# A change to a kernel

A Trainium2 kernel in raw Bass. Each change is traced through the code before it is run; then its result is given, and at the end why.

## The inputs

From the reference program:

~~~python
kernel_name = 'mk_perceiver_d1_seqx_r2_522e7c'
~~~

The reference program's inputs, by name, type and shape:

~~~text
x: float32 [1, 256, 512]
ctx_1024: float32 [1, 25088, 512]
L0_xattn_Wq: float32 [512, 512]
L0_xattn_Wk: float32 [512, 512]
L0_xattn_Wv: float32 [512, 512]
L0_xattn_gq: float32 [32]
L0_xattn_bq: float32 [32]
L0_xattn_gk: float32 [32]
L0_xattn_bk: float32 [32]
L0_xattn_Wp: float32 [512, 512]
L0_xattn_bp: float32 [512]
L0_attn_qkv_w: float32 [512, 1536]
L0_attn_qkv_b: float32 [1536]
L0_attn_out_w: float32 [512, 512]
L0_attn_out_b: float32 [512]
L0_ffn_ln_g: float32 [512]
L0_ffn_ln_b: float32 [512]
L0_ffn_router_w: float32 [512, 8]
L0_ffn_up_W: float32 [8, 512, 2048]
L0_ffn_up_b: float32 [8, 2048]
L0_ffn_down_W: float32 [8, 2048, 512]
L0_ffn_down_b: float32 [8, 512]
L0_ffn_spec0_W: float32 [2, 2048, 2048]
L0_ffn_spec0_b: float32 [2, 2048]
L0_ffn_ln0_g: float32 [2, 2048]
L0_ffn_ln0_b: float32 [2, 2048]
L0_ffn_spec1a_W: float32 [2, 2048, 1024]
L0_ffn_spec1a_b: float32 [2, 1024]
L0_ffn_spec1b_W: float32 [2, 1024, 2048]
L0_ffn_spec1b_b: float32 [2, 2048]
L0_ffn_ln1_g: float32 [2, 2048]
L0_ffn_ln1_b: float32 [2, 2048]
L0_ffn_spec2_W: float32 [2, 2048, 2048]
L0_ffn_spec2_b: float32 [2, 2048]
~~~

## The kernel

This version passes the check below. Parts that the changes do not touch are left out, as marked.

~~~python
from contextlib import ExitStack
import concourse.bass as bass
from concourse import mybir
TOK, C, H, D = 256, 512, 16, 32
NK = 25088
P = 128
TT, CT = TOK // P, C // P
KT = NK // P
HG = P // D
NG = H // HG
F, E, HALVES = 2048, 8, 2
FT = F // P
# ... lines 13 to 30 left out
OUT_TILES = {"up0": 16, "up1": 16, "up2": 16, "up3": 16, "spec0": 16, "spec1a": 8, "spec1b": 16,
             "spec2": 16, "down0": 0, "down1": 0, "down2": 0, "down3": 0}
NORMS = ["spec0", "spec1b"]
NORM_OUT = {"spec0": "h1", "spec1b": "h2"}
STEPS = {
# ... lines 36 to 40 left out
NORM_AFTER = {layer: norm for (layer, _), (step, norm) in STEPS.items() if step == "apply"}
def layer_chunks(name, kt):
    return (E // HALVES) if name.startswith("down") else OUT_TILES[name] * kt * P // CHUNK
ROOT_STEPS = 4
ROOT_OPS = 3 + 3 * ROOT_STEPS
CHUNKS = {n: layer_chunks(n, kt) for n, _, kt, *_ in LAYERS}
CHUNKS_HALF = sum(CHUNKS.values())
# ... lines 48 to 55 stand in the diff
    EARLY_BASE[_n] = sum(EARLY[m] for m in EARLY_BASE)
# ... lines 57 to 66 stand in the diff
for _n, _per in (("up_b", 4 * FT), ("spec0_b", FT), ("ln0_g", FT), ("ln0_b", FT), ("spec1a_b", 8),
                 ("spec1b_b", FT), ("ln1_g", FT), ("ln1_b", FT), ("spec2_b", FT)):
    COLS[_n] = (BIAS_COLS, _per)
    BIAS_COLS += 2 * _per
# ... lines 71 to 73 left out
def perceiver_block(nc, a, out, NKT=KT):
    f32, f32r = mybir.dt.float32, mybir.dt.float32r
    ALU, ACT, AX = mybir.AluOpType, mybir.ActivationFunctionType, mybir.AxisListType.X
    nq = (NKT - 4) // UNROLL
    life = ExitStack()
    with life:
        def sb(name, shape, dt=f32, scope=life):
            return scope.enter_context(nc.sbuf_tensor(name, shape, dt))
        def ps(name, shape, scope):
            return scope.enter_context(nc.psum_tensor(name, shape, f32))
        def sem(name):
            return life.enter_context(nc.semaphore(name))
        named = {}
        def once(name):
            if name not in named:
                named[name] = sem(name)
            return named[name]
# ... lines 91 to 93 left out
        wv = sb("wv", [P, CT, C], f32, setup)
        centre = sb("centre", [P, P], f32, setup)
        head_vecs = sb("head_vecs", [P, 4, D], f32, setup)
        x_t = sb("x_t", [P, CT, TOK], f32, setup)
        big = [sb(f"setup_big{i}", [P, TT, C], f32, setup) for i in range(2)]
        q_parts = sb("q_parts", [P, TT, H, 4, D], f32, setup)
# ... lines 100 to 111 left out
        xn = sb("x_norm", [P, TT, C])
        ident = sb("ident", [P, P])
        neg_half = sb("neg_half", [P, 1])
        stat = sb("stat", [P, 4, 32])
# ... lines 116 to 121 left out
        rows = sb("bias_rows", [P, 5, C], f32, early)
# ... lines 123 to 128 left out
        wk_hi = sb("wk_hi", [P, CT, C], f32r, attn)
        wk_lo = sb("wk_lo", [P, CT, C], f32r, attn)
        wv_hi = sb("wv_hi", [P, CT, C], f32r, attn)
        wv_lo = sb("wv_lo", [P, CT, C], f32r, attn)
        q4 = sb("q4", [P, H, TOK], f32r, attn)
# ... lines 134 to 142 left out
        zeros = probs[-1][:, 0:2].rearrange("p h t -> p (h t)")
        ident_r = sb("ident_r", [P, P], f32r, attn)
        psum_a = ExitStack()
        o_ps = ps("o_ps", [P, NG, TOK], psum_a)
        kv_ps = ps("kv_ps", [P, 2, C], psum_a)
        s_ps = ps("s_ps", [P, HG, TOK], psum_a)
        t_ps = ps("t_ps", [P, 2, C], psum_a)
# ... lines 150 to 158 left out
        mid_t = sb("mid_t", [P, CT, TOK], f32, mid)
        causal = sb("causal", [P, TOK + P], f32, mid)
        masked = [sb(f"masked{i}", [P, TOK + P], f32, mid) for i in range(8)]
        norm = sb("lin_norm", [P, CT, TOK], f32, mid)
# ... lines 163 to 166 left out
        po = ps("po", [P, 4, 512], psum_m)
        psum_m.close()
        ffn = ExitStack()
        hid = {n: (sb(f"{n}_hi", [P, FT, TOK], f32r, ffn), sb(f"{n}_lo", [P, FT, TOK], f32r, ffn))
               for n in ("h1", "h2")}
        pre = sb("pre", [P, FT, TOK], f32, ffn)
        stage = [sb(f"stage{i}", [P, TOK], f32, ffn) for i in range(4)]
        sq = [sb(f"sq{i}", [P, 4, TOK], f32, ffn) for i in range(2)]
# ... lines 175 to 180 stand in the diff
        rt = sb("router_tmp", [P, 8, TT, E], f32, ffn)
        lower = sb("lower", [P, E, E], f32, ffn)
        psum_f = ExitStack()
        y_ps = ps("y_ps", [P, TT, C], psum_f)
        f_ps = ps("f_ps", [P, 4, 512], psum_f)
        m_ps = ps("m_ps", [P, 2, 512], psum_f)
        psum_f.close()
        ffn.close()
        def as_rows(t):
# ... lines 190 to 195 stand in the diff
        k_sq_made, k_sum_made = sem("k_sq_made"), sem("k_sum_made")
        k_kept = sem("k_kept")
        k_var_made, k_dev_made = sem("k_var_made"), sem("k_dev_made")
        k_normed, k_hi_made, k_split = sem("k_normed"), sem("k_hi_made"), sem("k_split")
        t_made = sem("t_made")
        kt_even_made, kt_odd_made = sem("kt_even_made"), sem("kt_odd_made")
        s_made, probs_made, av_made = sem("s_made"), sem("probs_made"), sem("av_made")
        v_copied = sem("v_copied")
        w_in = [sem(f"w_in{i}") for i in range(RAW)]
# ... lines 205 to 211 stand in the diff
        sq_made, sq_summed, var_made = sem("sq_made"), sem("sq_summed"), sem("var_made")
        root_step, scaled = sem("root_step"), sem("scaled")
        applied = sem("applied")
        done = sem("done")
        def wait(eng, s, v):
            if not isinstance(v, int) or v > 0:
                eng.wait_ge(s, v)
        def n_of(it, r, per=1, more=0):
# ... lines 220 to 224 left out
        def at(half, per_half, q, per_q, more):
            v = half * per_half + more
            return v if isinstance(q, int) and q == 0 else v + q * per_q
        def one(t, i):
            return t[:, i] if isinstance(i, int) else t[:, bass.ds(i, 1)].rearrange("p o t -> p (o t)")
        def per_row(ap2, n):
            return ap2.unsqueeze(2).to_broadcast([ap2.shape[0], ap2.shape[1], n])
        def repeat(ap2, n):
            return ap2.unsqueeze(1).to_broadcast([ap2.shape[0], n, ap2.shape[1]])
# ... lines 234 to 242 left out
        def _(sp):
            for name, dst in (("x", x), ("wq", wq), ("wk", wk), ("wv", wv), ("head_vecs", head_vecs)):
                sp.dma_start(dst[:], a[name]).then_inc(once(name + "_in"), 16)
            def load_ctx(it, r):
                wait(sp, ctx_lo_made, n_of(it, r, 1, -3))
# ... lines 248 to 255 left out
            for name, dst in (("bias_rows", rows), ("out_w", out_w), ("ln_rows", lnv),
                              ("router_w", router_w), ("down_b", down_b), ("bias_cols", vec)):
                sp.dma_start(dst[:], a[name]).then_inc(once(name + "_in"), 16)
            sp.wait_ge(once("q4_made"), NG)
            for name, dst in (("wp", wp), ("qkv_w", qkv_w)):
                sp.dma_start(dst[:], a[name]).then_inc(once(name + "_in"), 16)
# ... lines 262 to 269 left out
            for i in range(4):
                sp.wait_ge(w_lo_made, HALVES * CHUNKS_HALF + (i - RAW + 1))
                sp.sem_inc(w_in[i % RAW], 16)
# ... lines 273 to 276 left out
        def _(pool):
            g = nc.gpsimd
            own, count = sem("pool_own"), [0]
            def link(ins):
                count[0] += 1
                ins.then_inc(own, 1)
                pool.wait_ge(own, count[0])
            def deviations(n, tag):
                pool.wait_ge(once(tag + "_var"), 1)
                g.tensor_tensor(stat[:, 2, 0:n], stat[:, 3, 0:n], neg_half[:].to_broadcast([P, n]),
                                ALU.pow).then_inc(once(tag + "_dev"), 1)
# ... lines 288 to 296 left out
            link(g.affine_select(out=c3, in_=c3, compare_op=ALU.is_ge, fill=0.0, base=D - 1,
                                 pattern=[[D, HG], [0, D]], channel_multiplier=-1))
            g.tensor_tensor(centre[:], centre[:], ident[:], ALU.add).then_inc(once("consts"), 1)
            for i in range(2):
                link(g.memset(k_hl[i][:].bitcast(f32), 0.0))
# ... lines 302 to 311 stand in the diff
                g.tensor_tensor(ctx_lo[r % 2][:], raw[r % 4][:], ctx_hi[r % 2][:].bitcast(f32),
                                ALU.subtract).then_inc(ctx_lo_made, 1)
            def deviation(it, r):
                pool.wait_ge(k_sum_made, n_of(it, r, 1, 1))
                g.tensor_tensor(k_var[:, 1], k_var[:, 0], k_eps[:].to_broadcast([P, H]), ALU.add)\
                    .then_inc(k_var_made, 1)
                pool.wait_ge(k_var_made, n_of(it, r, 1, 1))
                wait(pool, k_normed, n_of(it, r))
                g.tensor_tensor(k_var[:, 2], k_var[:, 1], neg_half[:].to_broadcast([P, H]), ALU.pow)\
                    .then_inc(k_dev_made, 1)
            def step(it, r, last=False):
                if not last:
# ... lines 324 to 336 stand in the diff
                link(g.affine_select(out=causal[:, first:first + n], in_=causal[:, first:first + n],
                                     compare_op=ALU.is_ge, fill=0.0, base=0, pattern=[[1, n]],
                                     channel_multiplier=-1))
            g.memset(ones[:], 1.0).then_inc(once("mid_consts"), 1)
            deviations(TT, "x1")
            pool.wait_ge(once("x1n_made"), TT)
            g.tensor_tensor(x[:], x[:], repeat(rows[:, 1], TT), ALU.add).then_inc(once("x1_offset"), 1)
# ... lines 344 to 351 left out
            pool.sem_inc(h_made, 4)
            def low_tiles(half, dst, base):
                def make(q):
                    for i in range(4):
                        pool.wait_ge(h_hi_made, at(half, TILES_HALF, q, 4, base + i + 1))
# ... lines 357 to 360 left out
            with pool.Fori(0, HALVES) as half:
                for name, kind, kt, src, dst, e, last in LAYERS:
# ... lines 363 to 366 left out
                    if name in NORM_AFTER:
                        norm = NORM_AFTER[name]
# ... lines 369 to 372 left out
        def _(act):
            s = nc.scalar
            def sigmoid(it, r, grp):
                act.wait_ge(s_made, n_of(it, r, NG, grp + 1))
                act.wait_ge(av_made, n_of(it, r, NG, grp + 1))
                s.activation(probs[grp][:], s_ps[:], ACT.Sigmoid).then_inc(probs_made, 1)
            def copy_turned(it, r, grp):
                act.wait_ge(t_made, n_of(it, r, NG, grp + 1))
                wait(act, s_made, n_of(it, r, NG, grp - 3))
# ... lines 382 to 384 left out
            def square(it, r):
                act.wait_ge(k_made, n_of(it, r, 1, 1))
                wait(act, k_sum_made, n_of(it, r))
# ... lines 388 to 392 left out
            def step(it, r, keys=True):
                if not (is_first(it, r, 0) or is_first(it, r, 1)):
                    sigmoid(it, r - 2, 2)
                    copy_turned(it, r - 2, 3)
                    sigmoid(it, r - 2, 3)
                if not is_first(it, r, 0):
                    copy_turned(it, r - 1, 0)
                if keys:
                    square(it, r)
                if not is_first(it, r, 0):
                    sigmoid(it, r - 1, 0)
                    copy_turned(it, r - 1, 1)
                    sigmoid(it, r - 1, 1)
                    copy_turned(it, r - 1, 2)
# ... lines 407 to 419 left out
            def high(half, q, base, i):
# ... lines 421 to 434 left out
            def column(key, half, q, per_q, more):
                first, per = COLS[key]
                i = at(half, per, q, per_q, first + more)
                return vec[:, i:i + 1] if isinstance(i, int) else vec[:, bass.ds(i, 1)]
            with act.Fori(0, HALVES) as half:
                for name, kind, kt, src, dst, e, last in LAYERS:
                    per = OUT_TILES[name] // layer_chunks(name, kt)
                    for q in quads(act, name, kt):
                        for i in range(4):
                            for j in range(per):
# ... lines 445 to 453 left out
                                if kind == "gelu":
                                    act.wait_ge(h_made, at(half, TILES_HALF, q, 4 * per,
# ... lines 456 to 462 left out
                    step, norm = STEPS.get((name, "end"), (None, None))
                    if step == "squares":
                        k0 = NORMS.index(norm)
                        for k in range(4):
                            act.wait_ge(centred, half * 8 + (4 * k0 + k + 1))
                            if k >= 2:
                                act.wait_ge(sq_summed, half * 8 + (4 * k0 + k - 1))
                            s.activation(sq[k % 2][:], pre[:, 4 * k:4 * k + 4], ACT.Square)\
                                .then_inc(sq_made, 1)
                    if step == "apply":
                        k0 = NORMS.index(norm)
                        with act.Fori(0, 4) as q:
                            act.wait_ge(scaled, at(half, 8, q, 1, 4 * k0 + 1))
                            for i in range(4):
                                act.wait_ge(h_made, at(half, TILES_HALF, q, 4, STAGE_BASE[norm] + i + 1))
# ... lines 478 to 483 left out
        def _(dve):
            v = nc.vector
            own, count = sem("dve_own"), [0]
            def link(ins):
                count[0] += 1
                ins.then_inc(own, 1)
                dve.wait_ge(own, count[0])
                return ins
            def low(half, q, base, i):
                dve.wait_ge(w_hi_made, at(half, CHUNKS_HALF, q, 4, base + i + 1))
                v.tensor_tensor(w_lo[i][:], w_raw[i % RAW][:], w_hi[i][:].bitcast(f32), ALU.subtract)\
                    .then_inc(w_lo_made, 1)
            def row_stats(src, tag):
# ... lines 497 to 499 left out
                v.tensor_scalar(stat[:, 3, 0:TT], row_mean[:, :, 1], 1e-5, None, ALU.add)\
                    .then_inc(once(tag + "_var"), 1)
                dve.wait_ge(once(tag + "_dev"), 1)
            def layernorm_rows(dst, src, tag):
                row_stats(src, tag)
# ... lines 505 to 561 stand in the diff
                else:
                    dve.wait_ge(raw_in[r % 4], it * 16 + 16 * (r // 4 + 1))
                wait(dve, v_made, n_of(it, r, 1, -1))
                v.tensor_copy(ctx_hi[r % 2][:], raw[r % 4][:]).then_inc(ctx_hi_made, 1)
            def copy_turned(it, r, grp):
                dve.wait_ge(t_made, n_of(it, r, NG, grp + 1))
                wait(dve, s_made, n_of(it, r, NG, grp - 3))
# ... lines 569 to 571 left out
            def copy_values(it, r):
                dve.wait_ge(v_made, n_of(it, r, 1, 1))
                wait(dve, av_made, n_of(it, r, NG))
                v.tensor_copy(v_sb[r % 2][:], kv_ps[:, 1]).then_inc(v_copied, 1)
            def sum_squares(it, r):
                dve.wait_ge(k_sq_made, n_of(it, r, 1, 1))
                v.tensor_reduce(k_var[:, 0], k_sq[:], AX, ALU.add).then_inc(k_sum_made, 1)
# ... lines 579 to 583 left out
            def split_keys(it, r):
                dve.wait_ge(k_normed, n_of(it, r, 1, 1))
                hi, lo = (k_hl[r % 2][:, :, i, 0:D - 1] for i in range(2))
                wait(dve, t_made, n_of(it, r, NG, -NG))
                v.tensor_copy(hi, k_n[:]).then_inc(k_hi_made, 1)
                dve.wait_ge(k_hi_made, n_of(it, r, 1, 1))
                v.tensor_tensor(lo, k_n[:], hi.bitcast(f32), ALU.subtract).then_inc(k_split, 1)
            def step(it, r, keys=True, more=True):
                if not is_first(it, r, 0):
                    normalise(it, r - 1)
                    split_keys(it, r - 1)
                if not (is_first(it, r, 0) or is_first(it, r, 1)):
                    copy_turned(it, r - 2, 3)
                if not is_first(it, r, 0):
                    copy_values(it, r - 1)
                if more:
                    high_part(it, r + 1)
                if not is_first(it, r, 0):
                    copy_turned(it, r - 1, 0)
                if keys:
                    sum_squares(it, r)
# ... lines 605 to 612 stand in the diff
                    step(it, r)
            step(nq, 2)
            step(nq, 3, more=False)
            step(nq, 4, keys=False, more=False)
            copy_turned(nq, 3, 3)
            dve.wait_ge(av_made, NG * (NKT + 1))
            v.tensor_copy(o_t[:, 0:2], o_ps[:, 0:2]).then_inc(once("attention_done"), 1)
            dve.wait_ge(once("x_offset"), 1)
# ... lines 621 to 624 left out
            for i in range(TT):
                dve.wait_ge(once("x1n_turned"), i + 1)
                v.tensor_copy(mid_t[:, :, i * P:(i + 1) * P],
                              po[:, i].rearrange("p (c t) -> p c t", c=CT)).then_inc(once("x1_t_made"), 1)
            low(0, 0, 0, 0)
            low(0, 0, 0, 1)
            for i in range(TT):
# ... lines 632 to 634 left out
                dve.sem_inc(once("qkv_copied"), 1)
# ... lines 636 to 641 left out
            for i in range(TT):
                dve.wait_ge(once("qk_turned"), i + 1)
                for k in range(2):
                    v.tensor_copy(qk_t[:, k, :, i * P:(i + 1) * P],
                                  po[:, 2 * i + k].rearrange("p (g t) -> p g t", g=NG))\
                        .then_inc(once("qk_t_made"), 1)
            dve.wait_ge(once("mid_consts"), 1)
            for h in range(H):
                dve.wait_ge(once("lin_scores"), h + 1)
# ... lines 651 to 663 stand in the diff
            dve.wait_ge(once("x1_offset"), 1)
            for i in range(TT):
                dve.wait_ge(once("self_made"), i + 1)
                v.tensor_tensor(x[:, i], x[:, i], pm[:, 2 + i], ALU.add).then_inc(once("x2_made"), 1)
# ... lines 668 to 672 left out
            for i in range(TT):
                link(v.scalar_tensor_tensor(nx[:, i], xn[:, i], row_mean[:, i, 0:1], lnv[:, 0],
                                            ALU.subtract, ALU.mult))
                v.scalar_tensor_tensor(nx[:, i], nx[:, i], stat[:, 2, i:i + 1], lnv[:, 1],
                                       ALU.mult, ALU.add).then_inc(once("nx_made"), 1)
            for i in range(TT):
                dve.wait_ge(once("nx_turned"), i + 1)
                v.tensor_copy(nx_t[:, :, i * P:(i + 1) * P],
                              f_ps[:, i].rearrange("p (c t) -> p c t", c=CT)).then_inc(once("nx_t_made"), 1)
            dve.wait_ge(once("nx_t_made"), TT)
            link(v.tensor_copy(hid["xn"][0][:], nx_t))
            v.tensor_tensor(hid["xn"][1][:], nx_t, hid["xn"][0][:].bitcast(f32), ALU.subtract)\
# ... lines 685 to 688 left out
            v.tensor_tensor(rt[:, 0], lg, per_row(rt[:, 2, :, 0], E), ALU.subtract)\
                .then_inc(once("logits_less_max"), 1)
            dve.wait_ge(once("router_exp"), 1)
            link(v.tensor_reduce(rt[:, 2, :, 0], rt[:, 1], AX, ALU.add))
# ... lines 693 to 698 stand in the diff
            link(v.tensor_tensor(cmp[0], others, mine, ALU.is_gt))
            link(v.tensor_tensor(cmp[1], others, mine, ALU.is_equal))
            link(v.tensor_tensor(cmp[1], cmp[1], lower[:].unsqueeze(1).to_broadcast(shape), ALU.mult))
            link(v.tensor_tensor(cmp[0], cmp[0], cmp[1], ALU.add))
            link(v.tensor_reduce(rt[:, 4], cmp[0], AX, ALU.add))
            link(v.tensor_scalar(rt[:, 4], rt[:, 4], 2.0, None, ALU.is_lt))
            link(v.tensor_tensor(rt[:, 5], rt[:, 4], rt[:, 3], ALU.mult))
            link(v.tensor_reduce(rt[:, 2, :, 0], rt[:, 5], AX, ALU.add))
            link(v.reciprocal(rt[:, 2, :, 1], rt[:, 2, :, 0]))
# ... lines 708 to 713 stand in the diff
                v.tensor_copy(gate[:, 4 * k:4 * k + 4],
# ... lines 715 to 731 stand in the diff
                readers = [l[0] for l in LAYERS if l[3] == dst]
                before = [n for n in readers if order.index(n) <= k]
                if before:
                    end = CHUNK_BASE[before[-1]] + CHUNKS[before[-1]]
                else:
                    end = CHUNK_BASE[readers[-1]] + CHUNKS[readers[-1]]
                    dve.wait_ge(w_used, half * end + 4)
                    return
                dve.wait_ge(w_used, half * CHUNKS_HALF + (4 + end))
            def normalisation(half, what):
                if what is None:
                    return
                step, norm = what
                k0 = NORMS.index(norm)
                var, root, scratch = moment[:, 1], moment[:, 2], moment[:, 3]
                if step == "mean":
                    dve.wait_ge(mean_made, half * 2 + (k0 + 1))
                    v.tensor_copy(moment[:, 0], m_ps[:, 0, 0:TOK]).then_inc(mean_copied, 1)
                    dve.wait_ge(mean_copied, half * 2 + (k0 + 1))
                    for k in range(4):
                        part = pre[:, 4 * k:4 * k + 4]
                        v.tensor_tensor(part, part, repeat(moment[:, 0], 4), ALU.subtract)\
                            .then_inc(centred, 1)
                if step == "squares":
                    for k in range(4):
                        dve.wait_ge(sq_made, half * 8 + (4 * k0 + k + 1))
                        v.tensor_reduce(sums[:, 1 + k], sq[k % 2][:].rearrange("p f t -> p t f"), AX,
                                        ALU.add).then_inc(sq_summed, 1)
                if step == "variance":
# ... lines 761 to 766 left out
                    dve.wait_ge(var_made, half * 2 + (k0 + 1))
# ... lines 768 to 776 left out
                    for k in range(4):
                        part = pre[:, 4 * k:4 * k + 4]
                        v.tensor_tensor(part, part, repeat(root, 4), ALU.mult).then_inc(scaled, 1)
                if step == "apply":
                    after = next(layer for layer, n in NORM_AFTER.items() if n == norm)
# ... lines 782 to 788 stand in the diff
                    for q in quads(dve, name, kt):
                        if kind == "gelu":
                            free(half, dst, name)
# ... lines 792 to 799 stand in the diff
                        if isinstance(q, int) and q == 0:
                            normalisation(half, STEPS.get((name, "four")))
                    if kind == "norm":
                        dve.wait_ge(f_read, half * TILES_HALF + (FILL_BASE[name] + FT + 4))
# ... lines 804 to 807 left out
            dve.wait_ge(w_used, 4 + HALVES * CHUNKS_HALF)
            v.tensor_tensor(x[:], x[:], y_ps[:], ALU.add).then_inc(once("result"), 1)
        @block.tensor
        def _(pe):
# ... lines 812 to 818 left out
            pe.wait_ge(once("consts"), 1)
            pe.wait_ge(once("wk_in"), 16)
            for c in range(CT):
                for b in range(CT):
                    dst = (t_ps[:, c % 2, b * P:(b + 1) * P] if c < 2 else
                           o_ps[:, 2 * (c % 2) + b // 2, (b % 2) * P:(b % 2 + 1) * P])
                    ins = t.matmul(dst, wk[:, b, c * P:(c + 1) * P], centre[:], start=True, stop=True)
            ins.then_inc(once("wk_centred"), 1)
            turn_rows(lambda c, i: s_ps[:, c, i * P:(i + 1) * P], xn, "xn_made", "xn_turned")
            pe.wait_ge(once("x_t_made"), 1)
            pe.wait_ge(once("wq_in"), 16)
            for i in range(TT):
                for c in range(CT):
# ... lines 832 to 855 stand in the diff
                ins = t.matmul(kv_ps[:, which], left[r % 2][:, c], right[:, c],
                               start=(c == 0 and n == 0), stop=(c == CT - 1 and n == 2))
                if c == CT - 1 and n == 2:
                    ins.then_inc((k_made, v_made)[which], 1)
            def projection(it, r, first, last):
                for m in range(first, last):
                    if m == 0:
                        pe.wait_ge(ctx_lo_made, n_of(it, r, 1, 1))
                        wait(pe, k_kept, n_of(it, r))
                    if m == 12:
                        wait(pe, v_copied, n_of(it, r))
                    project(it, r, m // 12, m % 12 // 3, m % 3)
            def turn_keys(it, r, grp):
                if grp == 0:
                    pe.wait_ge(k_split, n_of(it, r, 1, 1))
                wait(pe, kt_even_made, n_of(it, r, 2 * NG, 2 * (grp - 1)))
                wait(pe, kt_odd_made, n_of(it, r, 2 * NG, 2 * (grp - 1)))
                for n in range(HG // 2):
                    h = HG * grp + 2 * n
                    parts = k_hl[r % 2][:, h:h + 2].rearrange("p h a d -> p (h a d)")
# ... lines 876 to 878 left out
            def scores(it, r, grp):
                pe.wait_ge(kt_even_made, n_of(it, r, 2 * NG, 2 * (grp + 1)))
                pe.wait_ge(kt_odd_made, n_of(it, r, 2 * NG, 2 * (grp + 1)))
                wait(pe, probs_made, n_of(it, r, NG, grp))
# ... lines 883 to 886 left out
            def attend(it, r, grp):
                pe.wait_ge(probs_made, n_of(it, r, NG, grp + 1))
# ... lines 889 to 892 left out
                ins.then_inc(av_made, 1)
            QUARTER, BEFORE = 6, 4
            def step(it, r, project_it=True):
                for q in range(4):
                    a0, a1 = QUARTER * q, QUARTER * (q + 1)
                    half_way = a0 + BEFORE
                    if project_it:
                        projection(it, r, a0, half_way)
                    if not too_early(it, r, q - 2):
                        scores(it, *group(r, q - 2))
                    if project_it:
                        projection(it, r, half_way, a1)
                    if not too_early(it, r, q - 1):
                        turn_keys(it, *group(r, q - 1))
                    if not too_early(it, r, q - 3):
                        attend(it, *group(r, q - 3))
            def group(r, q):
# ... lines 910 to 916 stand in the diff
                    step(it, r)
            step(nq, 2)
            step(nq, 3)
            step(nq, 4, project_it=False)
# ... lines 921 to 935 left out
            for i in range(TT):
                pe.wait_ge(once("x1_t_made"), i + 1)
                wait(pe, once("qkv_copied"), i)
# ... lines 939 to 943 left out
            pe.sem_inc(w_used, 2)
# ... lines 945 to 951 left out
            def lin_scores(h):
                grp, first = h // HG, D * (h % HG)
                q, k = (qk_t[first:first + D, i, grp] for i in range(2))
                pe.wait_ge(once("qk_t_made"), 2 * TT)
                wait(pe, once("lin_masked"), h - 3)
                t.matmul(pm[:, h % 4, 0:TOK], k[:, 0:P], q, start=True, stop=True)
                t.matmul(pm[:, h % 4, TOK:TOK + P], k[:, P:TOK], q[:, P:TOK], start=True, stop=True)\
# ... lines 959 to 971 stand in the diff
            pe.wait_ge(once("mid_consts"), 1)
            for h in range(HG):
                lin_scores(h)
            for grp in range(NG):
                if grp + 1 < NG:
# ... lines 977 to 983 stand in the diff
                    ins = t.matmul(pm[:, 2 + i], mid_t[:, c, i * P:(i + 1) * P], out_w[:, c],
                                   start=(c == 0), stop=(c == CT - 1))
                ins.then_inc(once("self_made"), 1)
            turn_rows(lambda c, i: f_ps[:, i, c * P:(c + 1) * P], nx, "nx_made", "nx_turned")
            pe.wait_ge(once("nx_t_made"), TT)
            pe.wait_ge(once("router_w_in"), 16)
            for i in range(TT):
                for c in range(CT):
                    ins = t.matmul(m_ps[:, 0, i * E:(i + 1) * E], nx_t[:, c, i * P:(i + 1) * P],
                                   router_w[:, c], start=(c == 0), stop=(c == CT - 1))
            ins.then_inc(once("logits"), 1)
            pe.wait_ge(once("gates"), 1)
# ... lines 996 to 1007 stand in the diff
            pe.wait_ge(once("gates_copied"), 2)
            def moments(half, what):
                step, norm = what or (None, None)
                k0 = NORMS.index(norm) if norm else 0
                if step == "mean":
                    pe.wait_ge(pre_summed, half * 2 + (k0 + 1))
                    t.matmul(m_ps[:, 0, 0:TOK], mean_w[:], sums[:, 0], start=True, stop=True)\
                        .then_inc(mean_made, 1)
                if step == "variance":
                    for k in range(4):
                        pe.wait_ge(sq_summed, half * 8 + (4 * k0 + k + 1))
# ... lines 1019 to 1021 left out
            with pe.Fori(0, HALVES) as half:
                for name, kind, kt, src, dst, e, last in LAYERS:
                    s_hi, s_lo = hid[src]
                    per = OUT_TILES[name] // layer_chunks(name, kt)
# ... lines 1026 to 1031 left out
                    for q in quads(pe, name, kt):
                        for i in range(4):
                            pe.wait_ge(w_lo_made, at(half, CHUNKS_HALF, q, 4, CHUNK_BASE[name] + i + 1))
# ... lines 1035 to 1043 left out
                            for j in range(per):
                                n = i * per + j
                                slot = n % 4
                                pe.wait_ge(f_read, at(half, TILES_HALF, q, 4 * per, FILL_BASE[name] + n + 1))
# ... lines 1048 to 1058 left out
                            ins.then_inc(w_used, 1)
# ... lines 1060 to 1083 left out
    for half in range(HALVES):
        for name, kind, kt, src, dst, e, last in LAYERS:
# ... lines 1086 to 1120 left out
~~~

## The check

Each version is built for the chip and then run in the instruction-level simulator with its race detector on. The run must end, and the outputs must be finite and agree with the reference within bounds. A version can fail by a data race, a semaphore race, a deadlock, NaN or inf, wrong values, a read of memory that it has not written, or a refusal by the build. The simulator fills memory that was never written with NaN and refuses most reads of bytes that still belong to an earlier tile.

## Change 1, to the kernel above

~~~diff
--- before.py
+++ after.py
@@ -48,8 +48,8 @@
 TILES_HALF = sum(OUT_TILES.values())
 EARLY = {n: max(0, OUT_TILES[n] - CHUNKS[n]) for n in CHUNKS}
 EARLY_HALF = sum(EARLY.values())
-CHUNK_BASE, FILL_BASE, EARLY_BASE, STAGE_BASE, GATED_BASE = {}, {}, {}, {}, {}
-_stage = _gated = 0
+CHUNK_BASE, FILL_BASE, EARLY_BASE, STAGE_BASE = {}, {}, {}, {}
+_stage = 0
 for _n, _kind, _kt, _src, _dst, _e, _last in LAYERS:
     CHUNK_BASE[_n] = sum(CHUNKS[m] for m in CHUNK_BASE)
     FILL_BASE[_n] = sum(OUT_TILES[m] for m in FILL_BASE)
@@ -57,10 +57,6 @@
     for _m in ([_n] if _kind == "gelu" else []) + ([NORM_AFTER[_n]] if _n in NORM_AFTER else []):
         STAGE_BASE[_m] = _stage
         _stage += OUT_TILES[_m]
-        if _last or _m in NORMS:
-            GATED_BASE[_m] = _gated
-            _gated += OUT_TILES[_m]
-GATED_HALF = _gated
 SOURCE = {"spec0": "up0", "spec1a": "up1", "spec1b": "spec1a", "spec2": "up2",
           "down0": "spec0", "down1": "spec1b", "down2": "spec2", "down3": "up3"}
 COLS, BIAS_COLS = {}, 0
@@ -175,6 +171,8 @@
         hid["xn"] = (sb("xn_hi", [P, CT, TOK], f32r, ffn), sb("xn_lo", [P, CT, TOK], f32r, ffn))
         gate = sb("gate", [P, E, TOK], f32, ffn)
         gate_t = sb("gate_t", [E, TOK], f32, ffn)
+        gate_parts = sb("gate_parts", [E, 2, TOK], f32r, ffn)
+        pick = sb("pick", [E, E], f32r, ffn)
         mean_w = sb("mean_w", [P, P], f32, ffn)
         moment = sb("moment", [P, 4, TOK], f32, ffn)
         sums = sb("sums", [P, 5, TOK], f32, ffn)
@@ -190,6 +188,7 @@
             return t.rearrange("p a b -> p (a b)").rearrange("p (t c) -> p t c", t=TT)
         nx_t, nx = pre[:, 0:CT], as_rows(pre[:, 8:12])
         cmp = [pre[:, 4 + i, 0:TT * E * E].rearrange("p (t e f) -> p t e f", t=TT, e=E) for i in range(2)]
+        q_turned_in = [s_ps[:], t_ps[:].rearrange("p a (b c) -> p (a b) c", b=2)]
         raw_in = [sem(f"raw_in{i}") for i in range(4)]
         ctx_hi_made, ctx_lo_made = sem("ctx_hi_made"), sem("ctx_lo_made")
         k_made, v_made = sem("k_made"), sem("v_made")
@@ -205,7 +204,6 @@
         w_hi_made, w_lo_made, w_used = sem("w_hi_made"), sem("w_lo_made"), sem("w_used")
         f_made = sem("f_made")
         f_read = sem("f_read")
-        gated = sem("gated")
         h_hi_made, h_made = sem("h_hi_made"), sem("h_made")
         pre_summed, mean_made = sem("pre_summed"), sem("mean_made")
         mean_copied, centred = sem("mean_copied"), sem("centred")
@@ -302,10 +300,6 @@
                 link(g.memset(k_hl[i][:, :, 0, D - 1:D].bitcast(f32), 1.0))
             g.memset(zeros, 0.0).then_inc(once("zeros_made"), 1)
             deviations(TT, "x")
-            deviations(TT * H, "q")
-            pool.wait_ge(once("xn_made"), TT)
-            pool.wait_ge(once("bias_rows_in"), 16)
-            g.tensor_tensor(x[:], x[:], repeat(rows[:, 0], TT), ALU.add).then_inc(once("x_offset"), 1)
             def low_part(it, r):
                 pool.wait_ge(ctx_hi_made, n_of(it, r, 1, 1))
                 wait(pool, v_made, n_of(it, r, 1, -1))
@@ -324,13 +318,18 @@
                     low_part(it, r + 1)
                 deviation(it, r)
             low_part(0, 0)
-            step(0, 0)
+            low_part(0, 1)
+            deviations(TT * H, "q")
+            deviation(0, 0)
             step(0, 1)
             with pool.Fori(0, nq) as it:
                 for r in range(2, 6):
                     step(it, r)
             step(nq, 2)
             step(nq, 3, last=True)
+            pool.wait_ge(once("xn_made"), TT)
+            pool.wait_ge(once("bias_rows_in"), 16)
+            g.tensor_tensor(x[:], x[:], repeat(rows[:, 0], TT), ALU.add).then_inc(once("x_offset"), 1)
             pool.wait_ge(once("attention_done"), 2)
             link(g.memset(causal[:], 1.0))
             for first, n in ((0, TOK), (TOK, P)):
@@ -505,57 +504,19 @@
                 for i in range(TT):
                     v.tensor_scalar(dst[:, i], src[:, i], row_mean[:, i, 0:1], stat[:, 2, i:i + 1],
                                     ALU.subtract, ALU.mult).then_inc(once(tag + "n_made"), 1)
-            def layernorm(dst, src, cen, sqr, eps, tag):
+            def layernorm(dst, src, cen, sqr, eps, tag, meanwhile):
                 n, w = dst.shape[1], dst.shape[2]
                 link(v.tensor_reduce(stat[:, 1, 0:n], src, AX, ALU.add))
                 link(v.tensor_scalar(stat[:, 0, 0:n], stat[:, 1, 0:n], 1.0 / w, None, ALU.mult))
                 link(v.tensor_tensor(cen, src, per_row(stat[:, 0, 0:n], w), ALU.subtract))
+                dve.sem_inc(once(tag + "_read"), 1)
                 link(v.tensor_tensor(sqr, cen, cen, ALU.mult))
                 link(v.tensor_reduce(stat[:, 1, 0:n], sqr, AX, ALU.add))
                 v.tensor_scalar(stat[:, 3, 0:n], stat[:, 1, 0:n], 1.0 / w, eps, ALU.mult, ALU.add)\
                     .then_inc(once(tag + "_var"), 1)
+                meanwhile()
                 dve.wait_ge(once(tag + "_dev"), 1)
                 link(v.tensor_tensor(dst, cen, per_row(stat[:, 2, 0:n], w), ALU.mult))
-            dve.wait_ge(once("consts"), 1)
-            link(v.tensor_copy(ident_r[:], ident[:]))
-            dve.wait_ge(once("x_in"), 16)
-            layernorm_rows(xn, x, "x")
-            dve.wait_ge(once("wv_in"), 16)
-            link(v.tensor_copy(wv_hi[:], wv[:]))
-            v.tensor_tensor(wv_lo[:], wv[:], wv_hi[:].bitcast(f32), ALU.subtract)\
-                .then_inc(once("wv_split"), 1)
-            dve.wait_ge(once("xn_turned"), TT)
-            v.tensor_copy(x_t[:], s_ps[:]).then_inc(once("x_t_made"), 1)
-            dve.wait_ge(once("wk_centred"), 1)
-            for c in range(CT):
-                wk_ps = (t_ps[:, c % 2] if c < 2 else
-                         o_ps[:, 2 * (c % 2):2 * (c % 2) + 2].rearrange("p g t -> p (g t)"))
-                link(v.tensor_copy(wk_hi[:, c], wk_ps))
-                link(v.tensor_tensor(wk_lo[:, c], wk_ps, wk_hi[:, c].bitcast(f32), ALU.subtract))
-            dve.sem_inc(once("wk_split"), 1)
-            dve.wait_ge(once("q_made"), 1)
-            heads = [b[:].rearrange("p t (h d) -> p (t h) d", h=H) for b in big]
-            qn, tmp = heads
-            layernorm(qn, kv_ps[:].rearrange("p t (h d) -> p (t h) d", h=H), qn, tmp, 1e-5, "q")
-            dve.wait_ge(once("head_vecs_in"), 16)
-            gq, bq, gk, bk = (repeat(head_vecs[:, i], TT * H) for i in range(4))
-            link(v.tensor_tensor(qn, qn, gq, ALU.mult))
-            link(v.tensor_tensor(qn, qn, bq, ALU.add))
-            link(v.tensor_scalar(big[0][:], big[0][:], float(D) ** -0.5, None, ALU.mult))
-            link(v.tensor_tensor(tmp, qn, bk, ALU.mult))
-            link(v.tensor_reduce(stat[:, 0, 0:TT * H], tmp, AX, ALU.add))
-            link(v.tensor_tensor(qn, qn, gk, ALU.mult))
-            link(v.tensor_tensor(tmp[:, :, 0:D - 1], qn[:, :, 0:D - 1],
-                                 qn[:, :, D - 1:D].to_broadcast([P, TT * H, D - 1]), ALU.subtract))
-            link(v.tensor_copy(tmp[:, :, D - 1], stat[:, 0, 0:TT * H]))
-            parts = q_parts[:].rearrange("p t h a d -> p (t h) a d")
-            link(v.tensor_copy(parts[:, :, 0].bitcast(f32r), tmp))
-            link(v.tensor_tensor(parts[:, :, 2], tmp, parts[:, :, 0], ALU.subtract))
-            link(v.tensor_copy(parts[:, :, 1], parts[:, :, 0]))
-            v.tensor_copy(parts[:, :, 3], parts[:, :, 2]).then_inc(once("q_split"), 1)
-            for grp in range(NG):
-                dve.wait_ge(once("q_turned"), grp + 1)
-                v.tensor_copy(q4[:, HG * grp:HG * grp + HG], s_ps[:]).then_inc(once("q4_made"), 1)
             def high_part(it, r):
                 if isinstance(it, int):
                     dve.wait_ge(raw_in[r % 4], 16 * (it + r // 4 + 1))
@@ -605,8 +566,49 @@
                 if not is_first(it, r, 0):
                     copy_turned(it, r - 1, 1)
                     copy_turned(it, r - 1, 2)
+            dve.wait_ge(once("consts"), 1)
+            link(v.tensor_copy(ident_r[:], ident[:]))
+            dve.wait_ge(once("x_in"), 16)
+            layernorm_rows(xn, x, "x")
+            dve.wait_ge(once("wv_in"), 16)
+            link(v.tensor_copy(wv_hi[:], wv[:]))
+            v.tensor_tensor(wv_lo[:], wv[:], wv_hi[:].bitcast(f32), ALU.subtract)\
+                .then_inc(once("wv_split"), 1)
+            dve.wait_ge(once("xn_turned"), TT)
+            v.tensor_copy(x_t[:], s_ps[:]).then_inc(once("x_t_made"), 1)
+            dve.wait_ge(once("wk_centred"), 1)
+            for c in range(CT):
+                wk_ps = (t_ps[:, c % 2] if c < 2 else
+                         o_ps[:, 2 * (c % 2):2 * (c % 2) + 2].rearrange("p g t -> p (g t)"))
+                link(v.tensor_copy(wk_hi[:, c], wk_ps))
+                link(v.tensor_tensor(wk_lo[:, c], wk_ps, wk_hi[:, c].bitcast(f32), ALU.subtract))
+            dve.sem_inc(once("wk_split"), 1)
             high_part(0, 0)
-            step(0, 0)
+            high_part(0, 1)
+            dve.wait_ge(once("q_made"), 1)
+            heads = [b[:].rearrange("p t (h d) -> p (t h) d", h=H) for b in big]
+            qn, tmp = heads
+            layernorm(qn, kv_ps[:].rearrange("p t (h d) -> p (t h) d", h=H), qn, tmp, 1e-5, "q",
+                      lambda: sum_squares(0, 0))
+            dve.wait_ge(once("head_vecs_in"), 16)
+            gq, bq, gk, bk = (repeat(head_vecs[:, i], TT * H) for i in range(4))
+            link(v.tensor_tensor(qn, qn, gq, ALU.mult))
+            link(v.tensor_tensor(qn, qn, bq, ALU.add))
+            link(v.tensor_scalar(big[0][:], big[0][:], float(D) ** -0.5, None, ALU.mult))
+            link(v.tensor_tensor(tmp, qn, bk, ALU.mult))
+            link(v.tensor_reduce(stat[:, 0, 0:TT * H], tmp, AX, ALU.add))
+            link(v.tensor_tensor(qn, qn, gk, ALU.mult))
+            link(v.tensor_tensor(tmp[:, :, 0:D - 1], qn[:, :, 0:D - 1],
+                                 qn[:, :, D - 1:D].to_broadcast([P, TT * H, D - 1]), ALU.subtract))
+            link(v.tensor_copy(tmp[:, :, D - 1], stat[:, 0, 0:TT * H]))
+            parts = q_parts[:].rearrange("p t h a d -> p (t h) a d")
+            link(v.tensor_copy(parts[:, :, 0].bitcast(f32r), tmp))
+            link(v.tensor_tensor(parts[:, :, 2], tmp, parts[:, :, 0], ALU.subtract))
+            link(v.tensor_copy(parts[:, :, 1], parts[:, :, 0]))
+            v.tensor_copy(parts[:, :, 3], parts[:, :, 2]).then_inc(once("q_split"), 1)
+            for grp in range(NG):
+                dve.wait_ge(once("q_turned"), grp + 1)
+                v.tensor_copy(q4[:, HG * grp:HG * grp + HG], q_turned_in[grp % 2]).then_inc(once("q4_made"), 1)
             step(0, 1)
             with dve.Fori(0, nq) as it:
                 for r in range(2, 6):
@@ -651,13 +653,12 @@
                 wait(dve, once("lin_used"), h // HG - 1)
                 v.tensor_tensor(masked[h % 8][:], pm[:, h % 4, 0:TOK + P], causal[:], ALU.mult)\
                     .then_inc(once("lin_masked"), 1)
-            for k in range(2):
-                dve.wait_ge(once("lin_used"), 2 * k + 2)
-                both = slice(2 * k, 2 * k + 2)
-                values, weights = (po[:, 2 * j + k].rearrange("p (g t) -> p g t", g=2) for j in range(2))
-                link(v.tensor_scalar(norm[:, both], weights, 1e-6, None, ALU.add))
-                link(v.reciprocal(norm[:, both], norm[:, both]))
-                v.tensor_tensor(mid_t[:, both], values, norm[:, both], ALU.mult)\
+            for grp in range(NG):
+                dve.wait_ge(once("lin_used"), grp + 1)
+                values, weights = po[:, grp, 0:TOK], po[:, grp, TOK:2 * TOK]
+                link(v.tensor_scalar(norm[:, grp], weights, 1e-6, None, ALU.add))
+                link(v.reciprocal(norm[:, grp], norm[:, grp]))
+                v.tensor_tensor(mid_t[:, grp], values, norm[:, grp], ALU.mult)\
                     .then_inc(once("lin_t_made"), 1)
             low(0, 0, 0, 2)
             low(0, 0, 0, 3)
@@ -693,6 +694,7 @@
             link(v.reciprocal(rt[:, 2, :, 1], rt[:, 2, :, 0]))
             link(v.tensor_tensor(rt[:, 3], rt[:, 1], per_row(rt[:, 2, :, 1], E), ALU.mult))
             dve.wait_ge(once("router_consts"), 1)
+            v.tensor_copy(pick[:], ident[0:E, 0:E])
             shape = [P, TT, E, E]
             mine = rt[:, 3].unsqueeze(3).to_broadcast(shape)
             others = rt[:, 3].unsqueeze(2).to_broadcast(shape)
@@ -708,6 +710,9 @@
             v.tensor_tensor(rt[:, 5], rt[:, 5], per_row(rt[:, 2, :, 1], E), ALU.mult)\
                 .then_inc(once("gates"), 1)
             dve.wait_ge(once("gates_turned"), 1)
+            link(v.tensor_copy(gate_parts[:, 0], m_ps[0:E, 1, 0:TOK]))
+            v.tensor_tensor(gate_parts[:, 1], m_ps[0:E, 1, 0:TOK], gate_parts[:, 0].bitcast(f32),
+                            ALU.subtract).then_inc(once("gate_split"), 1)
             v.tensor_copy(gate_t[:], m_ps[0:E, 1, 0:TOK]).then_inc(once("gate_t_made"), 1)
             for k in range(2):
                 dve.wait_ge(once("gates_spread"), k + 1)
@@ -715,17 +720,18 @@
                               f_ps[:, 2 * k:2 * k + 2].rearrange("p a (b c) -> p (a b) c", b=2))\
                     .then_inc(once("gates_copied"), 1)
             dve.wait_ge(once("gates_copied"), 2)
-            def high_tile(half, q, per_q, name, dst, e, last, n, gates_before):
+            def high_tile(half, q, per_q, name, dst, e, last, n):
                 if name in NORMS:
                     dve.wait_ge(applied, at(half, 2 * FT, q, per_q, FT * e + n + 1))
                 else:
                     dve.wait_ge(f_read, at(half, TILES_HALF, q, per_q, FILL_BASE[name] + n + 1 + 4))
-                tile = stage[n % 4][:]
+                tile, high = stage[n % 4][:], one(hid[dst][0], q * per_q + n)
                 if last:
-                    v.tensor_tensor(tile, tile, one(gate, half * (E // 2) + e), ALU.mult)\
-                        .then_inc(gated, 1)
-                    dve.wait_ge(gated, at(half, GATED_HALF, q, per_q, gates_before + n + 1))
-                v.tensor_copy(one(hid[dst][0], q * per_q + n), tile).then_inc(h_hi_made, 1)
+                    factor = one(gate, half * (E // 2) + e)
+                    v.tensor_tensor(high, tile, factor, ALU.mult)
+                    v.tensor_tensor(tile, tile, factor, ALU.mult).then_inc(h_hi_made, 1)
+                else:
+                    v.tensor_copy(high, tile).then_inc(h_hi_made, 1)
             def free(half, dst, name):
                 order = [l[0] for l in LAYERS]
                 k = order.index(name)
@@ -782,7 +788,7 @@
                     with dve.Fori(0, 4) as q:
                         free(half, NORM_OUT[norm], after)
                         for i in range(4):
-                            high_tile(half, q, 4, norm, NORM_OUT[norm], k0, True, i, GATED_BASE[norm])
+                            high_tile(half, q, 4, norm, NORM_OUT[norm], k0, True, i)
             with dve.Fori(0, HALVES) as half:
                 for name, kind, kt, src, dst, e, last in LAYERS:
                     per = OUT_TILES[name] // layer_chunks(name, kt)
@@ -792,8 +798,7 @@
                         for i in range(4):
                             if kind == "gelu":
                                 for j in range(per):
-                                    high_tile(half, q, 4 * per, name, dst, e, last, i * per + j,
-                                              GATED_BASE.get(name))
+                                    high_tile(half, q, 4 * per, name, dst, e, last, i * per + j)
                             low(half, q, CHUNK_BASE[name] + 4, i)
                             if i == 1:
                                 normalisation(half, STEPS.get((name, "second")))
@@ -832,24 +837,6 @@
                     ins = t.matmul(kv_ps[:, i], x_t[:, c, i * P:(i + 1) * P], wq[:, c],
                                    start=(c == 0), stop=(c == CT - 1))
             ins.then_inc(once("q_made"), 1)
-            pe.wait_ge(once("q_split"), 1)
-            for grp in range(NG):
-                wait(pe, once("q4_made"), grp)
-                for h in range(HG):
-                    for i in range(TT):
-                        ins = t.transpose(s_ps[:, h, i * P:(i + 1) * P],
-                                          q_parts[:, i, HG * grp + h].rearrange("p a d -> p (a d)"),
-                                          ident[:])
-                ins.then_inc(once("q_turned"), 1)
-            pe.wait_ge(once("zeros_made"), 1)
-            pe.wait_ge(once("wk_split"), 1)
-            for i in range(2):
-                ins = t.matmul(o_ps[:, 2 * i:2 * i + 2].rearrange("p g t -> p (g t)"), zeros[:, 0:P],
-                               zeros, start=True, stop=True)
-            ins.then_inc(av_made, NG)
-            pe.wait_ge(once("wv_split"), 1)
-            pe.wait_ge(once("q4_made"), NG)
-            pe.sem_inc(w_used, 2)
             def project(it, r, which, c, n):
                 hi, lo = ((wk_hi, wk_lo), (wv_hi, wv_lo))[which]
                 left, right = ((ctx_hi, hi), (ctx_lo, hi), (ctx_hi, lo))[n]
@@ -910,7 +897,26 @@
                 return r - 1 + q // 4, q % 4
             def too_early(it, r, q):
                 return isinstance(it, int) and 4 * it + r - 1 + q // 4 < 0
+            pe.wait_ge(once("zeros_made"), 1)
+            pe.wait_ge(once("wk_split"), 1)
+            for i in range(2):
+                ins = t.matmul(o_ps[:, 2 * i:2 * i + 2].rearrange("p g t -> p (g t)"), zeros[:, 0:P],
+                               zeros, start=True, stop=True)
+            ins.then_inc(av_made, NG)
+            pe.wait_ge(once("wv_split"), 1)
+            pe.wait_ge(once("q_read"), 1)
             projection(0, 0, 0, 24)
+            pe.wait_ge(once("q_split"), 1)
+            for grp in range(NG):
+                wait(pe, once("q4_made"), grp - 1)
+                for h in range(HG):
+                    for i in range(TT):
+                        ins = t.transpose(q_turned_in[grp % 2][:, h, i * P:(i + 1) * P],
+                                          q_parts[:, i, HG * grp + h].rearrange("p a d -> p (a d)"),
+                                          ident[:])
+                ins.then_inc(once("q_turned"), 1)
+            pe.wait_ge(once("q4_made"), NG)
+            pe.sem_inc(w_used, 2)
             step(0, 1)
             with pe.Fori(0, nq) as it:
                 for r in range(2, 6):
@@ -959,13 +965,12 @@
                     .then_inc(once("lin_scores"), 1)
             def lin_values(grp):
                 pe.wait_ge(once("lin_masked"), HG * (grp + 1))
-                first = (grp % 2) * TOK
-                for i in range(TT):
-                    for j in range(2):
+                for j in range(2):
+                    for i in range(TT):
                         for h in range(HG):
                             head = HG * grp + h
                             left = ones[:] if j else qkv[:, i, 2 * C + D * head:2 * C + D * (head + 1)]
-                            ins = t.matmul(po[D * h:D * h + D, 2 * j + grp // 2, first + i * P:first + TOK],
+                            ins = t.matmul(po[D * h:D * h + D, grp, j * TOK + i * P:(j + 1) * TOK],
                                            left, masked[head % 8][:, i * TOK:TOK + i * P],
                                            start=(i == 0), stop=(i == TT - 1), skip_group_check=True)
                 ins.then_inc(once("lin_used"), 1)
@@ -977,7 +982,7 @@
                     for h in range(HG):
                         lin_scores(HG * (grp + 1) + h)
                 lin_values(grp)
-            pe.wait_ge(once("lin_t_made"), 2)
+            pe.wait_ge(once("lin_t_made"), NG)
             pe.wait_ge(once("out_w_in"), 16)
             for i in range(TT):
                 for c in range(CT):
@@ -996,12 +1001,15 @@
             for i in range(TT):
                 ins = t.transpose(m_ps[0:E, 1, i * P:(i + 1) * P], rt[:, 5, i], ident[:])
             ins.then_inc(once("gates_turned"), 1)
-            pe.wait_ge(once("gate_t_made"), 1)
+            pe.wait_ge(once("gate_split"), 1)
             for e in range(E):
-                ins = t.matmul(f_ps[:, e // 2, (e % 2) * TOK:(e % 2 + 1) * TOK],
-                               ident[0:E, e:e + 1].to_broadcast([E, P]), gate_t[:], start=True, stop=True)
+                for part in range(2):
+                    ins = t.matmul(f_ps[:, e // 2, (e % 2) * TOK:(e % 2 + 1) * TOK],
+                                   pick[:, e:e + 1].to_broadcast([E, P]), gate_parts[:, part],
+                                   start=(part == 0), stop=(part == 1))
                 if e % 4 == 3:
                     ins.then_inc(once("gates_spread"), 1)
+            pe.wait_ge(once("gate_t_made"), 1)
             pe.wait_ge(once("down_b_in"), 16)
             for i in range(TT):
                 t.matmul(y_ps[:, i], gate_t[:, i * P:(i + 1) * P], down_b[:], start=True, stop=True)
~~~

### Trace

1. Hunks in order.
- Tables: `GATED_BASE`, `_gated` and `GATED_HALF` go.
- SBUF: `gate_parts` [8,2,256] f32r and `pick` [8,8] f32r are added.
- `q_turned_in` names `s_ps` and `t_ps`; semaphore `gated` goes.
- Pool: the x offset moves behind the attention loop, and `low_part(0, 1)` goes before `deviations(TT * H, "q")`.
- DVE: `layernorm` gains `q_read` and `meanwhile`. The setup moves below the step definitions, with `high_part(0, 0)` and `(0, 1)` before the query norm.
- DVE linear attention: four groups, with `po` and `norm` indexed by `grp`; `lin_t_made` reaches 4.
- Router: `pick`, `gate_parts` and `gate_split` are added.
- `high_tile`: two multiplies replace multiply, wait, copy.
- PE: zeroing and `projection(0, 0, 0, 24)` go before the query transposes. `lin_values` uses one bank per group. The gate spread uses f32r pairs.

2. Removed names. Does anything printed still read `gated` or `GATED_BASE`? `high_tile` loses its parameter, and both callers end at `i)` and `i * per + j)`. Every printed use is gone. Semaphores: one is removed, `q_read` and `gate_split` are added, so the net is one more.

3. Can the first projection overwrite q in `kv_ps`? PE puts q into banks `kv_ps[:, 0]` and `[:, 1]` and raises `q_made`. DVE reads `src` twice, in the first reduce and in the subtraction into `cen`, both linked. Then `dve.sem_inc(once(tag + "_read"), 1)` runs. PE holds `pe.wait_ge(once("q_read"), 1)` before `projection`. `link` waits for completion, so a plain sequencer increment is sound here, and both banks are free.

4. Is there a cycle at startup?
- DVE: `high_part(0, 0)` needs `raw_in[0]` at 16. `high_part(0, 1)` needs `raw_in[1]` at 16, and its `v_made` threshold is 1-1=0, which is skipped. `ctx_hi_made` is 2.
- Pool: `low_part(0, 0)` and `low_part(0, 1)` need `ctx_hi_made` 1 and 2, and raise `ctx_lo_made` to 2. It then waits for `q_var`.
- DVE raises `q_read`, then `q_var`, then enters `sum_squares(0, 0)` and waits for `k_sq_made` 1.
- PE has `zeros_made`, `wk_split`, `wv_split`, `q_read` and `ctx_lo_made` 1. It runs 24 products and raises `k_made` and `v_made` to 1. The thresholds on `k_kept` and `v_copied` are 0.
- ACT `square(0, 0)` waits only for `k_made` 1 in its printed lines, and the rest is left out.
- DVE raises `k_sum_made`. Pool did `q_dev` first, then `deviation(0, 0)` with threshold 1.
- DVE goes on to `q_split`, PE to its transposes, DVE to `q4_made` 4, PE to `step(0, 1)`.

No edge leads back in these lines.

5. Does SP deliver the first two context tiles before its wait for `q4_made`? The loading calls are left out. Before the change Pool needed `bias_rows_in` ahead of `low_part(0, 0)`, so those bias loads could not sit behind a satisfied `ctx_lo_made` threshold. `n_of(it, r, 1, -3)` gives no wait for r up to 3. Nothing printed puts tiles 0 and 1 after the `q4_made` wait.

6. Do `ctx_hi`, `ctx_lo` or `k_sq`, now written before q4 exists, share bytes with `big` or `q_parts`? Their allocation lines are left out. The SP wait on `q4_made` guards `wp` and `qkv_w`, so something does reuse the setup region. No printed line puts the context or key tiles there. This remains a risk without a finding.

7. Transposes in two buffers. `t_ps` [P,2,512] viewed as `p (a b) c` is [P,4,256], the shape of `s_ps`. Group 0 goes to `s_ps` and group 1 to `t_ps`. Group 2 waits for `q4_made` 1, group 3 for 2, so each source has been copied. The earlier `t_ps` and `o_ps` contents (centred wk) were read before `wk_split`, and the x_t copy out of `s_ps` came before `x_t_made`; PE has waited on both. DVE reads one tensor while PE fills the other, in distinct banks. `pe.wait_ge(once("q4_made"), NG)` precedes `step(0, 1)`, whose first `turn_keys` writes `t_ps`. Closed.

8. Attention accumulators: the zero matmuls write `o_ps` after `wk_split` and raise `av_made` by 4. Their operand `zeros` is ready at `zeros_made`. The first `attend` comes later on the same PE queue.

9. Moving the x offset. Its reader, DVE, waits for `x_offset` only after its first `attention_done` increment. Pool makes the offset before waiting for `attention_done` 2, and `xn_made` orders it behind the norm's reads of `x`. `rows` is still used for `rows[:, 1]` later, so it is alive. No cycle.

10. Do the two linear sums in one bank destroy each other? For group 2 the bank is 2; quadrant h receives j=0, i=0 with start over columns 0:256, then i=1 adding at 128:256. Only then does j=1, i=0 start at 256:512 and clear the quadrant's bits, and i=1 adds at 384:512. The PSUM page of the Trainium skill says `first_mm` clears bits and keeps data. The value sum is already complete, and the new loop order with j outside makes it so. The moving widths are 256 and 128, matching the outputs.

11. Readers of those banks: DVE waits for `lin_used` grp+1 and reads columns 0:256 and 256:512 of bank grp, while PE may write only later banks. `norm[:, grp]` and `mid_t[:, grp]` are [P,256], and the old g index named the same group. `lin_t_made` is 4, and PE waits for `NG`. Old `po` contents were read before `qk_t_made` 4, required by `lin_scores`.

12. Gate parts. The first copy is linked, and the remainder reads PSUM plus one SBUF input, which is legal. `gate_split` covers the last part. For e=0, parts 0 and 1 start and add in columns 0:256, and e=1 starts after both have been issued. Matmuls complete in order, so bits cleared by e=1 belong to a finished sum. High plus remainder keeps nearly fp32 precision, and 1.0 is exact. `gate_t_made` is now awaited before `y_ps`, whose matmul is its reader.

13. `pick` has no increment of its own. Many linked DVE instructions follow before `gate_split`, and the Trainium skill calls VectorE's queue strict FIFO. PE reads after `gate_split`. `ident` is already valid. The write lands after the logits, when the mid-phase matmuls have finished. The additions are 2048 and 32 bytes in the `ffn` scope; the whole SBUF total cannot be formed from the printed lines.

14. `high_tile` with `last`. The first multiply reads `tile` and writes `high` as f32r; the second reads `tile` and overwrites it. Does the second need the first's result? Its inputs are `tile` and `factor`, never `high`, so no read-after-write is left unguarded; the removed `gated` wait covered just such a read. The remaining hazard is write-after-read on `tile`. VectorE's page says the next op does not start until the pipe empties, though it grants no visibility of results. The first op has likely consumed `tile` by then, and the second cannot overtake it, though neither is a wait or an explicit drain.

15. Does Pool see `high` complete? It waits for `h_hi_made`, raised by the second multiply, which covers the first through FIFO order. The tile's product rounded to f32r equals the old rounding of the fp32 product, up to one rounding, and Pool's remainder takes up any difference. `free` precedes the write to `hid`. Counts stay one increment per tile.

16. Weighing: no fault follows from printed lines. The riskiest new access is the unsignalled `v.tensor_tensor(high, tile, factor, ALU.mult)`, closed by the following same-queue multiply with `.then_inc(h_hi_made, 1)`. Next come the early writes of step 6, whose addresses are not shown. The forecast is a pass, with a data race as the alternative.

Verdict before the run: it passes the check (chance of passing: 79 in 100).

### Result

The version passed the check.

## Why change 1 passed

A near version failed with a data race:

~~~text
PsumBankConflict: PSUM bank conflict (core 0): DVE READ(po) and the earlier PE WRITE(po) both use PSUM bank 7, partitions 0-31, and nothing orders them: the earlier instruction is PE instruction #12759 and engine DVE is only synchronized with PE instructions through #12746.
Prior Instruction I-5848 :  PE Matmult out=[dt.float32@po_set+1920:[[2048, 32], [1, 128]]] in=[dt.float32@masked4_set+256:[[384, 128], [1, 128]], dt.float32@ones_set:[[32, 128], [1, 32]]] start_tensor_calc=False stop_tensor_calc=True tile_size=(128, 32) tile_position=(0, 0) 
[cut]
~~~

From that version to this one:

~~~diff
--- before.py
+++ after.py
@@ -656,6 +656,5 @@
             for grp in range(NG):
                 dve.wait_ge(once("lin_used"), grp + 1)
-                values, weights = (po[:, 2 * j + grp // 2, (grp % 2) * TOK:(grp % 2 + 1) * TOK]
-                                   for j in range(2))
+                values, weights = po[:, grp, 0:TOK], po[:, grp, TOK:2 * TOK]
                 link(v.tensor_scalar(norm[:, grp], weights, 1e-6, None, ALU.add))
                 link(v.reciprocal(norm[:, grp], norm[:, grp]))
@@ -967,11 +966,10 @@
             def lin_values(grp):
                 pe.wait_ge(once("lin_masked"), HG * (grp + 1))
-                first = (grp % 2) * TOK
-                for i in range(TT):
-                    for j in range(2):
+                for j in range(2):
+                    for i in range(TT):
                         for h in range(HG):
                             head = HG * grp + h
                             left = ones[:] if j else qkv[:, i, 2 * C + D * head:2 * C + D * (head + 1)]
-                            ins = t.matmul(po[D * h:D * h + D, 2 * j + grp // 2, first + i * P:first + TOK],
+                            ins = t.matmul(po[D * h:D * h + D, grp, j * TOK + i * P:(j + 1) * TOK],
                                            left, masked[head % 8][:, i * TOK:TOK + i * P],
                                            start=(i == 0), stop=(i == TT - 1), skip_group_check=True)
~~~

The place most exposed is the linear-attention normalisation, which now starts after each group: `dve.wait_ge(once("lin_used"), grp + 1)`. While DVE reads group `grp`, PE may already be writing the next one. The rule, from the PSUM page and the message, is that two engines must not use one bank and quadrant unordered, even at disjoint columns. This version keeps them apart with `po[:, grp, 0:TOK]` and `po[:, grp, TOK:2 * TOK]`, one bank per group.

The near version used bank `2 * j + grp // 2`, so groups 2 and 3 shared `po` banks 1 and 3. The blamed write at `po_set+1920` is 3*512 + 384. That is j=1, group 3, i=1, with `ones` as stationary and `masked4` (head 12) as moving. The DVE reader is not named; it is likely group 2's `weights` read, which had waited only for `lin_used` 3. The kernel before the change also shared banks, but waited for `2 * k + 2`, when both groups were finished.

One bank now holds both sums of a group, so a start for the weights clears the bits of the values. `for j in range(2):` outside `for i in range(TT):` finishes the values first. With i outside, the values' i=1 matmul would overwrite its columns; that was not run.

The trace in hindsight. The forecast was right. Steps 10 and 11 decided it: the first closes the cleared bits, the second the bank sharing, with "PE may write only later banks".

Step 14 leans on "the next op does not start until the pipe empties". The Vector page adds that an op that is not held starts earlier, and by its model the second multiply, with the same start quadrants, is not held. What remains is that it runs behind the first on an in-order queue and never reads `high`; neither is a wait or an explicit drain for its overwrite of `tile`.

Steps 5 and 6 rested on left-out lines, the context loads and the buffer addresses. The pass settles both for the simulator, and step 4's hidden part of `square`; it settles nothing about the chip.

To carry over. When a consumer's wait is split from pairs of groups to single groups, check that no PSUM bank and quadrant it reads is one the producer may still write for the next group; if sums then share a bank and quadrant, check that each is complete before the next start there.
